# PE warm-up matmuls in the attention phase: longer bursts in the opening steps and a new burst in the closing step

A Trainium2 kernel in raw Bass, reviewed for correctness before it was run.

## The reference

~~~python
import numpy as np
import jax
import jax.numpy as jnp
def _softmax(x, axis=-1):
    return jax.nn.softmax(x, axis=axis)
def _gelu(x):
    return jax.nn.gelu(x, approximate=True)
def _silu(x):
    return jax.nn.silu(x)
def _sigmoid(x):
    return jax.nn.sigmoid(x)
def _layernorm(x, axis=-1, eps=1e-05):
    m = jnp.mean(x, axis=axis, keepdims=True)
    v = jnp.var(x, axis=axis, keepdims=True)
    return (x - m) / jnp.sqrt(v + eps)
def _scatter_add(tgt, idx, src, axis=0):
    return tgt.at[idx].add(src)
def _segment_sum(src, seg, n):
    return jax.ops.segment_sum(src, seg, n)
kernel_name = 'mk_audio_tower_d1_tok_audfeat1024_r4_4cb25a'
def setup_inputs(seed: int=0):
    np.random.seed(seed)
    _w = jnp.asarray
    def _rec_inputs():
        import jax
        import jax.numpy as jnp
        _rk = jax.random.key(seed)
        x = -0.000125008 + 0.999885 * jax.random.normal(jax.random.fold_in(_rk, 1), (32, 375, 256), jnp.float32)
        return x
    x = _rec_inputs()
    def _L0_tok_setup():
        import jax, jax.numpy as jnp
        import numpy as np
        H = 32
        DECAY = 0.9
        key = jax.random.key(seed)
        ks = jax.random.split(key, 6)
        B, T, D = (8, 1024, 256)
        x = jax.random.normal(ks[0], (B, T, D), dtype=jnp.float32)
        s = 1.0 / np.sqrt(D)
        Wv = jax.random.normal(ks[1], (D, D), dtype=jnp.float32) * s
        bv = jax.random.normal(ks[2], (D,), dtype=jnp.float32) * s
        Wo = jax.random.normal(ks[3], (D, D), dtype=jnp.float32) * s
        bo = jax.random.normal(ks[4], (D,), dtype=jnp.float32) * s
        w = jnp.asarray(DECAY ** np.arange(H), dtype=jnp.float32)
        decay_w = w / jnp.sum(w)
        return {'x': x, 'Wv': Wv, 'bv': bv, 'Wo': Wo, 'bo': bo, 'decay_w': decay_w}
    _L0_tok_all = _L0_tok_setup()
    _L0_tok_in = {k: v for k, v in _L0_tok_all.items() if k in ('Wv', 'bv', 'Wo', 'bo', 'decay_w')}
    del _L0_tok_all
    def _L0_attn_setup():
        import jax, jax.numpy as jnp
        import numpy as np
        D_MODEL = 256
        N_HEADS = 16
        HEAD_DIM = D_MODEL // N_HEADS
        key = jax.random.key(seed)
        ks = jax.random.split(key, 9)
        s = 1.0 / np.sqrt(D_MODEL)
        inp = {'x': jax.random.normal(ks[0], (4, 512, D_MODEL), dtype=jnp.float32), 'wq': jax.random.uniform(ks[1], (D_MODEL, D_MODEL), jnp.float32, -s, s), 'bq': jax.random.uniform(ks[2], (D_MODEL,), jnp.float32, -s, s), 'wk': jax.random.uniform(ks[3], (D_MODEL, D_MODEL), jnp.float32, -s, s), 'bk': jax.random.uniform(ks[4], (D_MODEL,), jnp.float32, -s, s), 'wv': jax.random.uniform(ks[5], (D_MODEL, D_MODEL), jnp.float32, -s, s), 'bv': jax.random.uniform(ks[6], (D_MODEL,), jnp.float32, -s, s), 'wo': jax.random.uniform(ks[7], (D_MODEL, D_MODEL), jnp.float32, -s, s), 'bo': jax.random.uniform(ks[8], (D_MODEL,), jnp.float32, -s, s)}
        return inp
    _L0_attn_all = _L0_attn_setup()
    _L0_attn_in = {k: v for k, v in _L0_attn_all.items() if k in ('wq', 'bq', 'wk', 'bk', 'wv', 'bv', 'wo', 'bo')}
    del _L0_attn_all
    def _L0_ffn_setup():
        import jax, jax.numpy as jnp
        import numpy as np
        HIDDEN = 256
        N_ROUTED = 16
        N_SHARED = 2
        TOP_K = 2
        MID_R = HIDDEN // 4
        MID_S = HIDDEN // 2
        key = jax.random.key(seed)
        ks = jax.random.split(key, 8)
        s = 0.02
        return {'x': jax.random.normal(ks[0], (2, 256, HIDDEN), dtype=jnp.float32), 'router_w': jax.random.normal(ks[1], (HIDDEN, N_ROUTED), dtype=jnp.float32) * s, 'wg_r': jax.random.normal(ks[2], (N_ROUTED, HIDDEN, MID_R), dtype=jnp.float32) * s, 'wu_r': jax.random.normal(ks[3], (N_ROUTED, HIDDEN, MID_R), dtype=jnp.float32) * s, 'wd_r': jax.random.normal(ks[4], (N_ROUTED, MID_R, HIDDEN), dtype=jnp.float32) * s, 'wg_s': jax.random.normal(ks[5], (N_SHARED, HIDDEN, MID_S), dtype=jnp.float32) * s, 'wu_s': jax.random.normal(ks[6], (N_SHARED, HIDDEN, MID_S), dtype=jnp.float32) * s, 'wd_s': jax.random.normal(ks[7], (N_SHARED, MID_S, HIDDEN), dtype=jnp.float32) * s}
    _L0_ffn_all = _L0_ffn_setup()
    _L0_ffn_in = {k: v for k, v in _L0_ffn_all.items() if k in ('router_w', 'wg_r', 'wu_r', 'wd_r', 'wg_s', 'wu_s', 'wd_s')}
    del _L0_ffn_all
    return {'x': x, 'L0_tok_Wv': _L0_tok_in['Wv'], 'L0_tok_bv': _L0_tok_in['bv'], 'L0_tok_Wo': _L0_tok_in['Wo'], 'L0_tok_bo': _L0_tok_in['bo'], 'L0_tok_decay_w': _L0_tok_in['decay_w'], 'L0_attn_wq': _L0_attn_in['wq'], 'L0_attn_bq': _L0_attn_in['bq'], 'L0_attn_wk': _L0_attn_in['wk'], 'L0_attn_bk': _L0_attn_in['bk'], 'L0_attn_wv': _L0_attn_in['wv'], 'L0_attn_bv': _L0_attn_in['bv'], 'L0_attn_wo': _L0_attn_in['wo'], 'L0_attn_bo': _L0_attn_in['bo'], 'L0_ffn_router_w': _L0_ffn_in['router_w'], 'L0_ffn_wg_r': _L0_ffn_in['wg_r'], 'L0_ffn_wu_r': _L0_ffn_in['wu_r'], 'L0_ffn_wd_r': _L0_ffn_in['wd_r'], 'L0_ffn_wg_s': _L0_ffn_in['wg_s'], 'L0_ffn_wu_s': _L0_ffn_in['wu_s'], 'L0_ffn_wd_s': _L0_ffn_in['wd_s']}
def reference(x, L0_tok_Wv, L0_tok_bv, L0_tok_Wo, L0_tok_bo, L0_tok_decay_w, L0_attn_wq, L0_attn_bq, L0_attn_wk, L0_attn_bk, L0_attn_wv, L0_attn_bv, L0_attn_wo, L0_attn_bo, L0_ffn_router_w, L0_ffn_wg_r, L0_ffn_wu_r, L0_ffn_wd_r, L0_ffn_wg_s, L0_ffn_wu_s, L0_ffn_wd_s):
    import jax
    import jax.numpy as jnp
    def _L0_tok_ref(x, Wv, bv, Wo, bo, decay_w):
        import jax, jax.numpy as jnp
        import numpy as np
        H = 32
        DECAY = 0.9
        B, T, D = x.shape
        Hlen = decay_w.shape[0]
        x_pad = jnp.pad(x, ((0, 0), (Hlen, 0), (0, 0)))
        kernel = jnp.broadcast_to(decay_w[:, None, None], (Hlen, 1, D))
        s = jax.lax.conv_general_dilated(x_pad, kernel, window_strides=(1,), padding='VALID', dimension_numbers=('NWC', 'WIO', 'NWC'), feature_group_count=D)
        attended = s @ Wv.T + bv * jnp.sum(decay_w)
        return attended @ Wo.T + bo
    def _L0_attn_ref(x, wq, bq, wk, bk, wv, bv, wo, bo):
        import jax, jax.numpy as jnp
        import numpy as np
        D_MODEL = 256
        N_HEADS = 16
        HEAD_DIM = D_MODEL // N_HEADS
        b, s, d = x.shape
        h, hd = (N_HEADS, HEAD_DIM)
        q = (x @ wq + bq).reshape(b, s, h, hd).transpose(0, 2, 1, 3)
        k = (x @ wk + bk).reshape(b, s, h, hd).transpose(0, 2, 1, 3)
        v = (x @ wv + bv).reshape(b, s, h, hd).transpose(0, 2, 1, 3)
        scores = jnp.einsum('bhqd,bhkd->bhqk', q, k) / jnp.sqrt(jnp.float32(hd))
        causal = jnp.tril(jnp.ones((s, s), dtype=bool))
        scores = jnp.where(causal, scores, -jnp.inf)
        weights = jax.nn.softmax(scores, axis=-1)
        attn = jnp.einsum('bhqk,bhkd->bhqd', weights, v)
        attn = attn.transpose(0, 2, 1, 3).reshape(b, s, d)
        return attn @ wo + bo
    def _L0_ffn_ref(x, router_w, wg_r, wu_r, wd_r, wg_s, wu_s, wd_s):
        import jax, jax.numpy as jnp
        import numpy as np
        HIDDEN = 256
        N_ROUTED = 16
        N_SHARED = 2
        TOP_K = 2
        MID_R = HIDDEN // 4
        MID_S = HIDDEN // 2
        orig_shape = x.shape
        flat = x.reshape(-1, orig_shape[-1])
        gs = jnp.einsum('td,ndm->tnm', flat, wg_s)
        us = jnp.einsum('td,ndm->tnm', flat, wu_s)
        out = jnp.einsum('tnm,nmd->td', jax.nn.silu(gs) * us, wd_s)
        logits = (flat @ router_w).astype(jnp.float32)
        probs = jax.nn.softmax(logits, axis=-1)
        weights, indices = jax.lax.top_k(probs, TOP_K)
        weights = weights / (weights.sum(axis=-1, keepdims=True) + 1e-09)
        weights = weights.astype(x.dtype)
        comb = jnp.sum(jax.nn.one_hot(indices, N_ROUTED, dtype=x.dtype) * weights[..., None], axis=1)
        g = jnp.einsum('td,edm->tem', flat, wg_r)
        u = jnp.einsum('td,edm->tem', flat, wu_r)
        h = jax.nn.silu(g) * u
        h = h * comb[:, :, None]
        out = out + jnp.einsum('tem,emd->td', h, wd_r)
        return out.reshape(orig_shape)
    h = _L0_tok_ref(x, L0_tok_Wv, L0_tok_bv, L0_tok_Wo, L0_tok_bo, L0_tok_decay_w)
    h = h + _L0_attn_ref(_layernorm(h, axis=-1), L0_attn_wq, L0_attn_bq, L0_attn_wk, L0_attn_bk, L0_attn_wv, L0_attn_bv, L0_attn_wo, L0_attn_bo)
    h = h + _L0_ffn_ref(_layernorm(h, axis=-1), L0_ffn_router_w, L0_ffn_wg_r, L0_ffn_wu_r, L0_ffn_wd_r, L0_ffn_wg_s, L0_ffn_wu_s, L0_ffn_wd_s)
    return h
_drawn_inputs = setup_inputs
def setup_inputs(seed=0):
    import zlib
    import numpy as np
    out = dict(_drawn_inputs(seed))
    spreads = {}
    factors = {'L0_attn_bq': 8.0,
     'L0_attn_bk': 8.0,
     'L0_ffn_router_w': 3.248,
     'L0_ffn_wg_r': 3.172,
     'L0_ffn_wu_r': 2.985,
     'L0_ffn_wd_r': 2.993}
    for name, (base, spread) in spreads.items():
        noise = np.random.default_rng([zlib.crc32(name.encode()), seed]).standard_normal(out[name].shape)
        drawn = base * np.exp(spread * noise) if base else spread * noise
        out[name] = jnp.asarray(drawn.astype(out[name].dtype))
    for name, factor in factors.items():
        out[name] = (out[name] * factor).astype(out[name].dtype)
    return out
~~~

## The kernel before

This version passed the check below.

Parts that the change does not touch are left out, as marked.

~~~python
from contextlib import ExitStack
import concourse.bass as bass
from concourse import mybir
F32 = mybir.dt.float32
F32R = mybir.dt.float32r
BF16 = mybir.dt.bfloat16
I32 = mybir.dt.int32
U32 = mybir.dt.uint32
ALU = mybir.AluOpType
ACT = mybir.ActivationFunctionType
AX = mybir.AxisListType
P = 128
BANK = 512
EPS = 1e-5
MASKED = -3.0e38
class Shapes:
    def __init__(self, x, decay_w, wg_r, wg_s):
        self.B, self.S_in, self.D = x.shape
        self.TAPS = decay_w.shape[0]
        self.S = self.S_in + 1
        self.KC = self.D // P
        self.H = 16
# ... lines 23 to 56 left out
def attention_phase(nc, sem, sh, front, experts, h2_dram, x_sorted, y_sorted, pages_cleared,
                    x, tok_Wv, tok_bv, tok_Wo, tok_bo, decay_w, wq, bq, wk, bk, wv, bv, wo, bo):
    S, D, NT, T, B = sh.S, sh.D, sh.NT, sh.T, sh.B
    BAND = P + sh.TAPS
    GROUPS, UNITS = 4, 7
    CUT = [S - P * t for t in range(NT)]
    OFF = [0, CUT[0], CUT[0] + CUT[1]]
    PW = sum(CUT)
    ROWS = (0, P - 3 * sh.HD)
    MAX_ROW = P // 2 - 2
    SPAN = NT * P
    with ExitStack() as ctx:
        def sb(name, shape, dt=F32):
            return ctx.enter_context(nc.sbuf_tensor(name, shape, dt))
        bank = [ctx.enter_context(nc.psum_tensor(f"bank{i}", [P, BANK], F32)) for i in range(8)]
# ... lines 72 to 80 left out
        FILL = sh.PAGES * sh.PAGE * D // (B * P * 2)
# ... lines 82 to 173 left out
        taps_dram = nc.dram_tensor("taps_row", [1, P + BAND], F32, kind="Internal").ap()
# ... lines 175 to 178 left out
        with nc.Block() as block:
# ... lines 180 to 194 left out
            MIX_LOADS, QKV_LOADS, LATE_LOADS = 16 * 6, 16 * 5, 16 * 3
# ... lines 196 to 326 left out
        FIRST, LAST = -3, B
        LOOP_FROM, LOOPS = 1, (B - 6) // 2
        DENSE = 14
        class Step:
            def __init__(self, b, i, first_dense):
# ... lines 332 to 335 left out
                self.maxima = 0 <= self.real + 1 < B
                self.attend = 0 <= self.real < B
                self.finish = 0 <= self.real - 1 < B
                names = self.names(self.real)
                self.dense = {n: first_dense + k for k, n in enumerate(names)}
                self.after = first_dense + len(names)
            @staticmethod
            def names(b):
                mix, front, maxima, attend, finish = (0 <= b + d < B for d in (3, 2, 1, 0, -1))
                return (["hid0", "hid1"] * front + ["val0"] * maxima
                        + ["nT0", "nT1", "q0", "q1", "k0", "k1"] * front
                        + ["out0", "out1"] * finish + ["conv0", "conv1"] * mix + ["val1"] * maxima)
            def at(self, stage_shift, per, c):
                return (self.b + stage_shift) * per + c + self.i * (2 * per)
# ... lines 350 to 372 left out
                step_fn(s)
                at = s.after
        assert LOOP_FROM + 2 * LOOPS + 2 < B
        MAX_UNITS = [(0, (0, 1, 2, 3)), (1, (0, 1)), (1, (2, 3)), (2, (0,)), (2, (1,)), (2, (2,)), (2, (3,))]
        EXP_UNITS = [(2, (0, 1, 2, 3)), (1, (0, 1)), (1, (2, 3)), (0, (0,)), (0, (1,)), (0, (2,)), (0, (3,))]
        KEYS_OF = [P, 2 * P, S]
        LAST_UNIT = GROUPS * UNITS - 1
        assert LAST_UNIT % 3 == 0
        def max_bank(n):
            return bank_max[1 if n == LAST_UNIT else n % 3]
        def units_since_same_bank(n):
            return {0: 4, 1: 2, 2: 4, LAST_UNIT: 2}.get(n, 3)
        with nc.Block() as block:
            @block.tensor
            def _(eng):
                def open_bank(st, name):
                    par, k = st.product(name)
                    if st.dense[name] >= 2:
                        eng.wait_ge(dense_read, k - 1)
                    return bank_dense[par]
                def close(ins):
                    ins.then_inc(dense_done, 1)
                def split_product(out, pairs):
                    terms = [(a[i], m[j]) for a, m in pairs for i, j in ((0, 0), (0, 1), (1, 0))]
                    for n, (a, m) in enumerate(terms):
                        last = eng.matmul(out, a, m, start=(n == 0), stop=(n == len(terms) - 1),
                                          skip_group_check=True)
                    return last
                def split_rows(bank_, out, pairs, first):
                    terms = [(a[i], m[j]) for a, m in pairs for i, j in ((0, 0), (0, 1), (1, 0))]
                    for n, (a, m) in enumerate(terms):
                        last = eng.matmul(out, a, m, start=(first and n == 0), stop=(n == len(terms) - 1),
                                          skip_group_check=True)
                    return last
                def conv(st, j):
                    if j == 0:
                        eng.wait_ge(x_loaded[(st.b + 1) % 2], st.turn(3, 32, 32))
                    ps = open_bank(st, f"conv{j}")
                    xs = x_in[(st.b + 1) % 2]
                    for t in range(NT):
                        n = min(BAND, S - t * P)
                        kk = sh.T_in[t]
                        last = eng.matmul(ps[:, t * P:t * P + n], xs[0:kk, t, j * P:(j + 1) * P],
                                          band[0:kk, 0:n], start=(t == 0), stop=(t == NT - 1),
                                          skip_group_check=True)
                    close(last)
                def by_token(st, name, tiles, lhs, rhs):
                    ps = open_bank(st, name)
                    for n, t in enumerate(tiles):
                        tok = slice(t * P, t * P + T[t])
                        last = split_rows(ps, ps[0:T[t], n * D:(n + 1) * D],
                                          [([lhs[0][:, k, tok], lhs[1][:, k, tok]],
                                            [rhs[0][:, k, :], rhs[1][:, k, :]]) for k in range(2)], n == 0)
                    close(last)
                def hid_rows(st, n):
                    if n == 0:
                        eng.wait_ge(dense_read, st.read_before("conv1"))
                    by_token(st, f"hid{n}", [(0, 1), (2,)][n], mixed, w_mix)
                def normed_T(st, j):
                    ps = open_bank(st, f"nT{j}")
                    if j == 0:
                        eng.wait_ge(normed_done, st.at(2, NT, NT))
                    for t in range(NT):
                        last = eng.transpose(ps[:, t * P:t * P + T[t]], normed[0:T[t], t, j * P:(j + 1) * P],
                                             ident[0:T[t], 0:T[t]])
                    close(last)
                def query_key(st, name, j, w):
                    ps = open_bank(st, f"{name}{j}")
                    if name == "q" and j == 0:
                        par, k = st.product("nT1")
                        eng.wait_ge(dense_read, k + 1)
                    src = nT[st.b % 2]
                    close(split_product(ps[:, 0:S], [([w[0][:, k, j * P:(j + 1) * P], w[1][:, k, j * P:(j + 1) * P]],
                                                      [src[0][:, k, :], src[1][:, k, :]]) for k in range(2)]))
                def values(st, n):
                    by_token(st, f"val{n}", [(0, 1), (2,)][n], nT[(st.b + 1) % 2], w_v)
                def out_rows_(st, n):
                    if n == 0:
                        eng.wait_ge(attn_done, st.at(-1, 2, 2))
                    by_token(st, f"out{n}", [(0, 1), (2,)][n], attnT, w_o)
                def open_max(st, g, u):
                    n = g * UNITS + u
                    if u == 0 and g % 2 == 0:
                        eng.wait_ge(rows_loaded[(st.b + 1) % 2][g // 2], st.turn(1, 208, 208))
                    if not (st.b + 1 == 0 and isinstance(st.i, int) and n < 3):
                        eng.wait_ge(max_taken, st.at(1, GROUPS * UNITS, n + 1 - units_since_same_bank(n)))
                def scores_for_max(st, g, u, m):
                    ps = max_bank(g * UNITS + u)
                    t, heads = MAX_UNITS[u]
                    q, k = q_rows[(st.b + 1) % 2], k_rows[(st.b + 1) % 2]
                    w = KEYS_OF[t]
                    rows, slot = slice(64 * (g % 2), 64 * (g % 2) + 64), 4 * (g // 2) + heads[m]
                    last = eng.matmul(ps[0:T[t], m * w:(m + 1) * w], q[rows, slot, t * P:t * P + T[t]],
                                      k[rows, slot, 0:w], start=False, stop=(m == len(heads) - 1),
                                      skip_group_check=True)
                    if m == len(heads) - 1:
                        last.then_inc(max_scores, 1)
                def hide_later_keys(g, u):
                    ps = max_bank(g * UNITS + u)
                    t, heads = MAX_UNITS[u]
                    w, d, m = KEYS_OF[t], T[t], len(heads)
                    rows = slice(64 * (g % 2), 64 * (g % 2) + 64)
                    for h in (1, 0):
                        part, first = min(64, d - 64 * h), 64 * h
                        dst = ps[0:d, 0:m * w].rearrange("q (m w) -> q m w", w=w)[:, :, t * P + first:t * P + d]
                        group = slice(rows.start, rows.start + part)
                        eng.matmul(dst, own_row[group, h, 0:d], causal[group, h, 0:m, first:d],
                                   start=(h == 1), stop=False, skip_group_check=True)
                def open_exp(st, g, u):
                    n = g * UNITS + u
                    if u == 0 and g % 2 == 0:
                        eng.wait_ge(max_loaded[st.b % 2][g // 2], st.turn(0, 64, 64))
                    if not (st.b == 0 and isinstance(st.i, int) and n < 2):
                        eng.wait_ge(exp_done, st.at(0, GROUPS * UNITS, n - 1))
                def scores_for_exp(st, g, u, m):
                    ps = bank_exp[(g * UNITS + u) % 2]
                    t, heads = EXP_UNITS[u]
                    q, k = q_rows[st.b % 2], k_rows[st.b % 2]
                    w = CUT[t]
                    c, slot = 1 - g % 2, 4 * (g // 2) + heads[m]
                    last = eng.matmul(ps[0:T[t], m * w:(m + 1) * w],
                                      k[64 * c:64 * c + 64, slot, t * P:t * P + T[t]],
                                      q[64 * c:64 * c + 64, slot, t * P:S],
                                      start=(m == 0), stop=(m == len(heads) - 1), skip_group_check=True)
                    if m == len(heads) - 1:
                        last.then_inc(exp_scores, 1)
                def scores(st, g, u):
                    if st.maxima:
                        open_max(st, g, u)
                        hide_later_keys(g, u)
                    if st.attend:
                        open_exp(st, g, u)
                    for m in range(4):
                        if st.maxima and m < len(MAX_UNITS[u][1]):
                            scores_for_max(st, g, u, m)
                        if st.attend and m < len(EXP_UNITS[u][1]):
                            scores_for_exp(st, g, u, m)
                def products_with_values(st, g, shift, t):
                    par = (st.b + shift) % 2
                    e = 1 - g % 2
                    if g == 0 and t == 0:
                        eng.wait_ge(dense_read, st.read_before("val1"))
                    if t == 0 and not (st.b + shift == 0 and isinstance(st.i, int) and g == 0):
                        eng.wait_ge(odd_kept if g % 2 else even_kept, st.at(shift, 2, g // 2 + g % 2))
                    if t == 0:
                        eng.wait_ge(probs_masked, st.at(shift, GROUPS * NT, g * NT + NT))
                    kk = T[t]
                    for j in range(4):
                        last = eng.matmul(bank_pv[32 * j:32 * j + 32, t * P:S],
                                          val[par][0:kk, t, 4 * (g // 2) + j, 32 * e:32 * e + 32],
                                          probs[g % 2][0:kk, j, OFF[t]:OFF[t] + CUT[t]],
                                          start=(t == 0), stop=(t == NT - 1),
                                          tile_position=(0, 32 * j), skip_group_check=True)
                    if t == NT - 1:
                        last.then_inc(pv_done, 1)
                def spin(count):
                    for _ in range(count):
                        eng.matmul(bank_pv[:, 0:BANK], own_row[:, 0, :], causal[:, 0, :, :], start=True, stop=True)
                def step(st):
                    opening = isinstance(st.i, int)
                    for n in range(GROUPS * UNITS):
                        g, u = divmod(n, UNITS)
                        if opening and st.b == -2 and n == 9:
                            spin(12)
                        if opening and st.b in (-1, 0) and n == 6:
                            spin(6)
                        scores(st, g, u)
                        if n in (1, 2) and st.front:
                            hid_rows(st, n - 1)
                        if u == 4:
                            for t in range(NT):
                                if g == 0 and st.finish:
                                    products_with_values(st, 3, -1, t)
                                if g > 0 and st.attend:
                                    products_with_values(st, g - 1, 0, t)
                        if n == 7 and st.maxima:
                            values(st, 0)
                        if n == 9 and st.front:
                            normed_T(st, 0)
                            normed_T(st, 1)
                        if n in (13, 15) and st.front:
                            query_key(st, "q", (13, 15).index(n), w_q)
                        if n == 17 and st.front:
                            query_key(st, "k", 0, w_k)
                            query_key(st, "k", 1, w_k)
                        if n in (20, 22) and st.finish:
                            out_rows_(st, (20, 22).index(n))
                        if n in (24, 27) and st.mix:
                            conv(st, (24, 27).index(n))
                        if n == 27 and st.maxima:
                            values(st, 1)
                    if opening and st.b == -2:
                        spin(38)
                    if opening and st.b == 0:
                        eng.wait_ge(w_o_split, 1)
                run_steps(eng, step)
            @block.scalar
            def _(eng):
                def take_hi(st, name, dst, rows=P, bias=None):
                    par, k = st.product(name)
                    eng.wait_ge(dense_done, k + 1)
                    src = bank_dense[par][0:rows, 0:S]
                    if bias is None:
                        ins = eng.activation(dst, src, ACT.Copy)
                    else:
                        ins = eng.activation(dst, src, ACT.Identity, bias=bias)
                    ins.then_inc(dense_hi, 1)
                def normalise(st):
                    eng.wait_ge(shift_done, st.at(2, 1, 1))
                    for t in range(NT):
                        eng.activation(normed[0:T[t], t, :], hid[st.b % 2][0:T[t], t, :], ACT.Identity,
                                       bias=shift_by[0:T[t], t:t + 1], scale=rstd[0:T[t], t:t + 1])\
                            .then_inc(normed_done, 1)
                def keep(st, g, shift):
                    half, e = g // 2, 1 - g % 2
                    if not (isinstance(st.i, int) and st.b + shift == 0 and half == 0):
                        eng.wait_ge(joined, st.at(shift, 2, half))
                    eng.wait_ge(pv_done, st.at(shift, GROUPS, g + 1))
                    eng.activation(sum_of[e][:, :], bank_pv[:, 0:S], ACT.Copy, scale=strip_half[:, 1 - e:2 - e])
                    eng.activation(attn_of[e][:, :], bank_pv[:, 0:S], ACT.Copy, scale=strip_half[:, e:e + 1])\
                        .then_inc(odd_kept if e else even_kept, 1)
                def exps(st, g, u):
                    n = g * UNITS + u
                    if u == 0 and not (isinstance(st.i, int) and st.b == 0 and g < 2):
                        eng.wait_ge(pv_done, st.at(0, GROUPS, g - 1))
                    if isinstance(st.i, int) and st.b == 0 and (g, u) == (1, 0):
                        eng.wait_ge(w_o_split, 1)
                    eng.wait_ge(exp_scores, st.at(0, GROUPS * UNITS, n + 1))
                    t, heads = EXP_UNITS[u]
                    w = CUT[t]
                    first = heads[0]
                    eng.activation(probs[g % 2][0:T[t], first:first + len(heads), OFF[t]:OFF[t] + w],
                                   bank_exp[n % 2][0:T[t], 0:len(heads) * w].rearrange("k (m w) -> k m w", w=w),
                                   ACT.Exp).then_inc(exp_done, 1)
                def clear_pages(st, rows):
                    cleared = rows.rearrange("r d -> (r d)").rearrange("(b p a c) -> b p a c", b=B, p=P, a=2)
                    eng.dma_start(cleared[st.b + 2 * st.i],
                                  zeros[:, :].rearrange("p (a c) -> p a c", a=1).broadcast_to([P, 2, FILL]))\
                        .then_inc(pages_cleared, 16)
                def first_key_rows(st, half):
                    if half == 0:
                        _, k = st.product("k1")
                        eng.wait_ge(dense_read, k + 1)
                        eng.wait_ge(rows_cleared, 2)
                    for c in range(2):
                        for n, part in enumerate((0, 1, 0)):
                            eng.dma_start(k_rows[0][ROWS[c] + 16 * n:ROWS[c] + 16 * n + 16, 4 * half:4 * half + 4, :]
                                          .bitcast(F32),
                                          k_flat[part][64 * half:64 * half + 64, c, :].bitcast(F32)
                                          ).then_inc(rows_loaded[0][half], 16)
                def step(st):
                    opens = isinstance(st.i, int) and st.b == -2
                    for n in range(GROUPS * UNITS):
                        g, u = divmod(n, UNITS)
                        if opens and n in (20, 27):
                            first_key_rows(st, (20, 27).index(n))
                        if st.attend:
                            exps(st, g, u)
                        if n == 14 and st.attend:
                            clear_pages(st, x_sorted)
                        if n == 16 and st.attend:
                            clear_pages(st, y_sorted)
                        if n == 5 and st.finish:
                            keep(st, 3, -1)
                        if n == 7 and st.front:
                            normalise(st)
                        if st.front and n in (9, 10):
                            take_hi(st, f"nT{n - 9}", nT[st.b % 2][0][:, n - 9, :])
                        if n in (11, 18) and st.attend:
                            keep(st, (11, 18).index(n), 0)
                        if st.front and n == 13:
                            if not (isinstance(st.i, int) and st.b == -2):
                                for h in range(2):
                                    eng.wait_ge(rows_loaded[(st.b + 1) % 2][h], st.turn(1, 208, 208))
                        if st.front and n in (13, 15):
                            j = (13, 15).index(n)
                            take_hi(st, f"q{j}", q_flat[0][:, j, :], bias=bias_q[:, j:j + 1])
                        if st.front and n == 17:
                            for j in range(2):
                                take_hi(st, f"k{j}", k_flat[0][:, j, :], bias=bias_k[:, j:j + 1])
                        if st.mix and n in (25, 27):
                            j = (25, 27).index(n)
                            take_hi(st, f"conv{j}", mixed[0][:, j, :])
                        if n == 25 and st.attend:
                            keep(st, 2, 0)
                run_steps(eng, step)
            @block.vector
            def _(eng):
                HALF_1_AT = {10: (0, 1), 12: (2,), 14: (3,), 16: (4,)}
                HALF_0_AT = {21: (0,), 23: (1, 2), 25: (3,), 26: (4,)}
                HI = ["nT0", "nT1", "q0", "q1", "k0", "k1", "conv0", "conv1"]
                def take_lo(st, name, dst, hi, rows=P, bias=None):
                    par, k = st.product(name)
                    eng.wait_ge(dense_hi, st.hi_at + [m for m in HI if m in st.dense].index(name) + 1)
                    src = bank_dense[par][0:rows, 0:S]
                    if bias is None:
                        ins = eng.tensor_tensor(dst, src, hi.bitcast(F32), ALU.subtract)
                    else:
                        ins = eng.scalar_tensor_tensor(out=dst, in0=src, scalar=bias, in1=hi.bitcast(F32),
                                                       op0=ALU.add, op1=ALU.subtract)
                    ins.then_inc(dense_read, 1)
                def maxima(st, g, u):
                    n = g * UNITS + u
                    eng.wait_ge(max_scores, st.at(1, GROUPS * UNITS, n + 1))
                    t, heads = MAX_UNITS[u]
                    hf, e = g // 2, g % 2
                    w = KEYS_OF[t]
                    src = max_bank(n)[0:T[t], 0:len(heads) * w].rearrange("q (m w) -> q m w", w=w)
                    first = 4 * e + heads[0]
                    dst = neg_max[0:T[t], t, hf, first:first + len(heads)]
                    eng.tensor_reduce(dst, src, AX.X, ALU.max, negate=True).then_inc(max_taken, 1)
                def turn_maxima(st, half, shift):
                    parts = max_parts[half][:, :, 0:16].rearrange("q t (c s m) -> q t c s m", c=2, s=2)
                    whole = neg_max[:, :, half, :].rearrange("q t (c m) -> q t c m", c=2)
                    done = st.at(shift, 2, half + 1)
                    eng.wait_ge(max_taken, st.at(shift, GROUPS * UNITS, 2 * UNITS * (half + 1)))
                    eng.tensor_copy(parts[:, :, :, 0, :], whole).then_inc(max_hi, 1)
                    eng.wait_ge(max_hi, done)
                    eng.tensor_tensor(parts[:, :, :, 1, :], whole, parts[:, :, :, 0, :].bitcast(F32), ALU.subtract)\
                        .then_inc(max_lo, 1)
                    eng.wait_ge(max_lo, done)
                    eng.transpose(max_turned[half][:, :, :].rearrange("q t i -> q (t i)").bitcast(F32),
                                  max_parts[half][:, :, :].rearrange("q t i -> q (t i)").bitcast(F32)).then_inc(max_turns, 1)
                def hid_out(st, n):
                    par, k = st.product(f"hid{n}")
                    if n == 0 and not (isinstance(st.i, int) and st.b < 0):
                        eng.wait_ge(resid_done, st.at(0, NT, NT))
                    eng.wait_ge(dense_done, k + 1)
                    for m, t in enumerate([(0, 1), (2,)][n]):
                        last = eng.tensor_tensor(hid[st.b % 2][0:T[t], t, :], bank_dense[par][0:T[t], m * D:(m + 1) * D],
                                                 bias_mix[0:T[t], :], ALU.add)
                    last.then_inc(dense_read, 1)
                def norm_stats(st):
                    _, k = st.product("hid1")
                    eng.wait_ge(dense_read, k + 1)
                    for t in range(NT):
                        eng.bn_stats(stats[0:T[t], t, :], hid[st.b % 2][0:T[t], t, :]).then_inc(s_stats, 1)
                    for t in range(NT):
                        wait_alone(eng, s_stats, st.at(2, NT, t + 1), passed_dve)
                        eng.bn_aggr(moments[0:T[t], t, :], stats[0:T[t], t, :]).then_inc(moments_done, 1)
                def values(st, n):
                    par, k = st.product(f"val{n}")
                    if n == 0 and isinstance(st.i, int) and st.b == -1:
                        eng.wait_ge(val_cleared, 2)
                    eng.wait_ge(dense_done, k + 1)
                    for m, t in enumerate([(0, 1), (2,)][n]):
                        dst = val[(st.b + 1) % 2][0:T[t], t, :, :].rearrange("k a (q f) -> k a q f", q=4)[:, :, 0::3, :]
                        src = bank_dense[par][0:T[t], m * D:(m + 1) * D].rearrange("k (a e f) -> k a e f", e=2, f=16)
                        b = bias_v[0:T[t], :].rearrange("k (a e f) -> k a e f", e=2, f=16)
                        last = eng.tensor_tensor(dst, src, b, ALU.add)
                    last.then_inc(dense_read, 1)
                def out_sum(st, n):
                    if n == 0:
                        eng.wait_ge(resid_done, st.at(-1, NT, NT))
                        if not (isinstance(st.i, int) and st.b - 1 < 2):
                            eng.wait_ge(stored[(st.b - 1) % 2], st.turn(-3, 32, 32))
                    par, k = st.product(f"out{n}")
                    eng.wait_ge(dense_done, k + 1)
# ... lines 731 to 745 left out
                def step(st):
                    for n in range(GROUPS * UNITS):
                        g, u = divmod(n, UNITS)
                        if st.finish and n == 25:
                            out_sum(st, 1)
                        if st.mix and n == 26:
                            take_lo(st, "conv0", mixed[1][:, 0, :], mixed[0][:, 0, :])
                        if n == 19 and st.maxima:
                            turn_maxima(st, 0, 1)
                        if st.finish and n == 21:
                            out_sum(st, 0)
                        if st.maxima:
                            maxima(st, g, u)
                        if st.front and n == 2:
                            hid_out(st, 0)
                            hid_out(st, 1)
                            norm_stats(st)
                        if n == 4 and st.attend:
                            turn_maxima(st, 1, 0)
                        if st.maxima and n == 7:
                            values(st, 0)
                        if st.front and n in (9, 10):
                            j = n - 9
                            take_lo(st, f"nT{j}", nT[st.b % 2][1][:, j, :], nT[st.b % 2][0][:, j, :])
                        if st.finish and n in HALF_1_AT:
                            for piece in HALF_1_AT[n]:
                                gather_sums(st, 1, -1, piece)
# ... lines 773 to 775 left out
                        if st.front and n == 17:
                            for j in range(2):
                                take_lo(st, f"k{j}", k_flat[1][:, j, :], k_flat[0][:, j, :], bias=bias_k[:, j:j + 1])
                        if st.attend and n in HALF_0_AT:
                            for piece in HALF_0_AT[n]:
                                gather_sums(st, 0, 0, piece)
# ... lines 782 to 790 left out
                FULL_HI = len(HI)
# ... lines 792 to 797 left out
            def _(eng):
# ... lines 799 to 816 left out
                def normalise(st, half, shift):
                    if shift == 0:
                        if st.finish:
                            _, k = st.product("out1")
                            eng.wait_ge(dense_read, k + 1)
# ... lines 822 to 840 left out
                def residual(st):
                    par = (st.b + 1) % 2
                    eng.wait_ge(dense_read, st.read_before("hid1"))
                    if st.finish:
                        _, k = st.product("out1")
                        eng.wait_ge(dense_read, k + 1)
# ... lines 847 to 855 left out
                def step(st):
# ... lines 857 to 860 left out
                    for g in range(GROUPS):
                        if st.attend:
                            for t in reversed(range(NT)):
                                mask(st, g, t)
                        if g == 0 and st.finish:
                            join(st, 1, -1)
                        if g == 1 and st.finish:
                            normalise(st, 1, -1)
                        if g == 1 and st.attend:
                            join(st, 0, 0)
                        if g == 3 and st.maxima:
                            residual(st)
                    if st.attend:
                        normalise(st, 0, 0)
                run_steps(eng, step)
            @block.sync
            def _(eng):
# ... lines 878 to 890 left out
                def rows(st, half, name):
                    par = st.b % 2
                    flat, dst, order = (q_flat, q_rows, (0, 0, 1)) if name == "q" else (k_flat, k_rows, (0, 1, 0))
                    if half == 0:
                        _, k = st.product(f"{name}1")
                        wait_alone(eng, dense_read, k + 1, passed_sp)
                        if isinstance(st.i, int) and st.b < 0:
                            eng.wait_ge(rows_cleared, 2 * (st.b + 3))
                    if st.attend and name == "q":
                        eng.wait_ge(exp_done, st.at(0, GROUPS * UNITS, 2 * UNITS * (half + 1)))
                    for c in range(2):
# ... lines 902 to 935 left out
                def step(st):
                    if st.attend:
                        max_rows(st, 1, 0)
                    if isinstance(st.i, int) and st.real == B - 1:
# ... lines 940 to 944 left out
                    if st.maxima:
                        max_rows(st, 0, 1)
                    if st.finish:
                        store(st)
                    if st.mix:
# ... lines 950 to 970 left out
def routing_phase(nc, sem, sh, experts, routed, base, h2_dram, x_sorted, route_dram, page_dram):
    D, E, NS = sh.D, sh.E, sh.NS
    TOKENS = sh.B * sh.S
    TILES = 4
    PAGE = sh.PAGE
    GROUPS = -(-TOKENS // (TILES * P))
    FULL = TOKENS // (TILES * P)
    REST = (TOKENS - FULL * TILES * P) // P
    assert GROUPS == FULL + 1 and REST == 2
    UNROLL = 4
    LOOP_FROM, LOOPS = 2, 4
    LATE = LOOP_FROM + UNROLL * LOOPS
# ... lines 983 to 993 left out
    with ExitStack() as ctx:
        def sb(name, shape, dt=F32):
            return ctx.enter_context(nc.sbuf_tensor(name, shape, dt))
        bank = [ctx.enter_context(nc.psum_tensor(f"rbank{i}", [P, BANK], F32)) for i in range(8)]
# ... lines 998 to 1092 left out
        STATE, SLOT, WEIGHT, TOP = 13, 7, 5, 4
# ... lines 1094 to 1588 left out
class RoutedWeights:
# ... lines 1590 to 1598 left out
    def load(self, eng, piece):
        wg_r, wu_r, wd_r = self.sources
        MR = self.sh.MR
# ... lines 1602 to 1609 left out
def pages_phase(nc, sem, sh, routed, base, x_sorted, y_sorted, route_dram, page_dram, out_rows):
    D, E, MR = sh.D, sh.E, sh.MR
    FOURS = sh.PAGES // 4
    BATCHES = sh.B * sh.S // (2 * P)
    AHEAD, LAG = 5, 6
    USED = LAG + 2
    UNROLL = 4
    RING = 4
    LOOP_FROM, LOOPS = USED + 4, 8
# ... lines 1619 to 1634 left out
    with ExitStack() as ctx:
        def sb(name, shape, dt=F32):
            return ctx.enter_context(nc.sbuf_tensor(name, shape, dt))
        bank = [ctx.enter_context(nc.psum_tensor(f"pbank{i}", [P, BANK], F32)) for i in range(8)]
# ... lines 1639 to 1904 left out
def audio_tower(nc, x, tok_Wv, tok_bv, tok_Wo, tok_bo, decay_w, wq, bq, wk, bk, wv, bv, wo, bo,
                router_w, wg_r, wu_r, wd_r, wg_s, wu_s, wd_s, out):
    sh = Shapes(x, decay_w, wg_r, wg_s)
    def dram(name, shape, dt=F32):
        return nc.dram_tensor(name, shape, dt, kind="Internal").ap()
# ... lines 1910 to 1915 left out
    with ExitStack() as ctx:
        def sem(name):
            return ctx.enter_context(nc.semaphore(name))
        def sb(name, shape, dt=F32):
            return ctx.enter_context(nc.sbuf_tensor(name, shape, dt))
        pages_cleared = sem("pages_cleared")
        experts = SharedWeights(sh, sb, sem, router_w, wg_s, wu_s, wd_s)
        with ExitStack() as first_use:
            front = [[first_use.enter_context(nc.sbuf_tensor(f"{name}_{part}", [P, 2, sh.S], F32R))
# ... lines 1925 to 1933 left out
_INS = ['x', 'L0_tok_Wv', 'L0_tok_bv', 'L0_tok_Wo', 'L0_tok_bo', 'L0_tok_decay_w', 'L0_attn_wq', 'L0_attn_bq',
        'L0_attn_wk', 'L0_attn_bk', 'L0_attn_wv', 'L0_attn_bv', 'L0_attn_wo', 'L0_attn_bo', 'L0_ffn_router_w',
        'L0_ffn_wg_r', 'L0_ffn_wu_r', 'L0_ffn_wd_r', 'L0_ffn_wg_s', 'L0_ffn_wu_s', 'L0_ffn_wd_s']
def kernel(**inputs):
# ... lines 1938 to 1943 left out
    for name in _INS:
        a = _np.ascontiguousarray(inputs[name])
        arrays[f"in_{name}_dram"] = a
        args.append(nc.dram_tensor(f"in_{name}_dram", a.shape, _mybir.dt.from_np(a.dtype), kind="ExternalInput").ap())
    batch, tokens, dim = inputs["x"].shape
    out = nc.dram_tensor("out_0_dram", (batch, tokens + 1, dim), F32, kind="ExternalOutput").ap()
# ... lines 1950 to 1953 left out
~~~

## The change

TensorE runs at half clock until it has been busy for a few microseconds, so the attention phase fills known idle stretches with throwaway matmuls through `spin`. The change lengthens the bursts in the opening steps: 6 to 8 before the scores work at `n == 6`, and 38 to 58 after step -2. It also adds a burst of 40 in the closing step, where no batch is left to attend and PE would otherwise idle until the last output projection. The dummy products go to `bank_pv`, whose contents are not needed at those times, so that the projections run on a warm array.

~~~diff
--- before.py
+++ after.py
@@ -534,9 +534,9 @@
                         g, u = divmod(n, UNITS)
                         if opening and st.b == -2 and n == 9:
                             spin(12)
                         if opening and st.b in (-1, 0) and n == 6:
-                            spin(6)
+                            spin(8)
                         scores(st, g, u)
                         if n in (1, 2) and st.front:
                             hid_rows(st, n - 1)
                         if u == 4:
@@ -554,16 +554,18 @@
                             query_key(st, "q", (13, 15).index(n), w_q)
                         if n == 17 and st.front:
                             query_key(st, "k", 0, w_k)
                             query_key(st, "k", 1, w_k)
+                        if n == 20 and st.finish and not st.attend:
+                            spin(40)
                         if n in (20, 22) and st.finish:
                             out_rows_(st, (20, 22).index(n))
                         if n in (24, 27) and st.mix:
                             conv(st, (24, 27).index(n))
                         if n == 27 and st.maxima:
                             values(st, 1)
                     if opening and st.b == -2:
-                        spin(38)
+                        spin(58)
                     if opening and st.b == 0:
                         eng.wait_ge(w_o_split, 1)
                 run_steps(eng, step)
             @block.scalar
~~~

## The check

The check is the build for the chip, then a run in the instruction-level simulator with its race detector on. The run must end, and the outputs must be finite and agree with the reference within bounds. The ways it can end:

A. it passes
B. a data race: two accesses to the same memory (SBUF, PSUM or DRAM) that nothing orders, a PSUM bank conflict among them
C. a semaphore race: a wait that different increments can meet, or an increment or clear that is not ordered with a wait and can change what the wait sees
D. deadlock or hang: instructions wait on each other for ever, whether the build finds the cycle, the simulator stops, or the run times out
E. NaN or inf turns up in an output or on the way
F. wrong values: finite, but they differ from the reference by more than the check allows
G. a read of memory that was never written or still holds another tile's data, or an access out of bounds
H. the build refuses the kernel: no space, an operand or instruction that the hardware rules do not allow, or a check of the builder such as low-precision accumulation
I. the chip stops the program with an error

## The review, before the run

**What `spin` touches.** It issues `eng.matmul(bank_pv[:, 0:BANK], own_row[:, 0, :], causal[:, 0, :, :], start=True, stop=True)`. It reads two constants that `hide_later_keys` already uses, and overwrites the whole `bank_pv` bank. It neither waits nor increments. Its safety therefore depends on no live data or pending read of `bank_pv` at the point of call. The other user on PE is `products_with_values`, and the reader is ScalarE's `keep`.

**Opening bursts.**
- Steps -2 and -1 have neither `attend` nor `finish`, so nobody uses `bank_pv`. Going from 38 to 58 is only more time. Safe.
- In step 0 the burst at `n == 6` precedes the first `products_with_values(st, 0, 0, t)`, which runs at g = 1, u = 4, so n = 11. `finish` is false, so `keep(st, 3, -1)` does not run. That first product starts with `start=(t == 0)`. Safe with 8 as with 6.

**New closing burst, `if n == 20 and st.finish and not st.attend`.** `finish` needs 0 <= real-1 < B and `not attend` needs real outside 0..B-1, so only real = B = 32 qualifies. The loop covers steps 1 to 26, and this step is unrolled after it.

PE in that step:
- n = 4: `products_with_values(st, 3, -1, t)` for three tiles. The last matmul does `last.then_inc(pv_done, 1)`, bringing it to 31*4+4 = 128.
- n = 5 to 19: `scores` emits nothing because `maxima` and `attend` are false. `hid_rows`, `normed_T` and `query_key` need `front`, and `values` needs `maxima`. No instruction and no wait is emitted.
- n = 20: 40 matmuls into `bank_pv`. Only afterwards does `out_rows_` reach `eng.wait_ge(attn_done, ...)`.

The position n = 20 suggests time has passed, but on PE the burst comes directly behind the last value product.

ScalarE in that step runs `keep(st, 3, -1)`. It waits for `joined`, then `eng.wait_ge(pv_done, ...)` for 128. It then reads `bank_pv[:, 0:S]` twice, into `sum_of[0]` and `attn_of[0]`, and increments `even_kept` to 64 on the second read. Each read covers 376 columns.

Nothing orders those two reads before the burst. PE's last related wait, at t = 0 of group 3, is for `odd_kept`, which covers the reads of group 2. In earlier batches the read of group 3 is protected by the next batch's group 0, which waits for `even_kept`. After batch 31 there is no next batch, so that wait is never emitted. The `attn_done` wait would imply the reads are over, but it stands after the burst.

Timing gives no cover. The first dummy matmul can issue as soon as the last product has issued, while ScalarE has still to see `pv_done`. Forty matmuls of 512 columns last microseconds, spanning both reads. This is a PE write against a ScalarE read of the same bank and partitions. The Trainium skill's PSUM page calls that a collision, which the chip reports as an error without stalling either engine. If it went unseen, group 3's sums and products for batch 31 would be replaced by mask products.

A wait for `even_kept` at 2*32 = 64 before the burst, or moving it behind the `attn_done` wait, would close it.

**Other checks.**
- Semaphores: the change adds no increment or wait, so counts are unchanged and no cycle appears.
- Build: the matmul has the same form and operands as in the passing version, and 512 fp32 columns fill one bank.
- Uninitialised reads: `own_row` and `causal` have been in use since the opening steps.
- `bank_dense`: not touched by the burst, so `out_rows_` is only delayed.

Least trust: `spin(40)` at n = 20 of the last step.

A 3%, B 89%, C 1%, D 1%, E 2%, F 3%, G 0.5%, H 0.3%, I 0.2%.

Forecast: B.

## The result

The version failed with a data race.

~~~text
PsumBankConflict: PSUM bank conflict (core 0): Activation READ(bank5) and the earlier PE WRITE(bank5) both use PSUM bank 5, partitions 0-31, and nothing orders them: the earlier instruction is PE instruction #9373 and engine Activation is only synchronized with PE instructions through #9371. Two engines may not access one 2048-byte PSUM bank within the same 32-partition quadrant at the same time, reads included and whether or not their bytes overlap (here partitions 0-127 on PE and 0-127 on Activation): the bank is one single-ported RAM per partition and the hardware does not arbitrate. On trn2 the NEFF runs to completion and NRT reports TRAINIUM_NC_ERROR_TYPE_PSUM_COLLISION (NRT_EXEC_COMPLETED_WITH_ERR, code 1004), a colliding read can return corrupted data and a colliding Activation or DVE write is mostly dropped; measured for every pairing of a PE write, an Activation read or write and a DVE read or write in one block, clean across quadrants and across banks. Order the two with a semaphore wait, or put them on different banks. (neuron-cc's scheduler fences such pairs, in a pass concourse does not run; Tile serializes the accesses to each PSUM bank.)
Prior Instruction I-3606 :  PE Matmult out=[dt.float32@bank5_set:[[512, 128], [1, 512]]] in=[dt.bfloat16@causal_set:[[1024, 128], [1, 512]], dt.bfloat16@own_row_set:[[256, 128], [1, 128]]] start_tensor_calc=True stop_tensor_calc=True tile_size=(128, 128) tile_position=(0, 0) 
Current Instruction I-4684 : ACT Activation wait:S[pv_done]>=128 out=[dt.float32@sum_of_even_set:[[376, 128], [1, 376]]] in=[dt.float32@bank5_set:[[512, 128], [1, 376]], 0, dt.float32@strip_half_set+1:[[2, 128], [1, 1]], 0] func=ActivationFunctionType.Copy 
~~~

## The repair

A later version passed the same check. Against the failing version:

~~~diff
--- before.py
+++ after.py
@@ -550,19 +550,20 @@
                         if n == 9 and st.front:
                             normed_T(st, 0)
                             normed_T(st, 1)
                         if n in (13, 15) and st.front:
                             query_key(st, "q", (13, 15).index(n), w_q)
                         if n == 17 and st.front:
                             query_key(st, "k", 0, w_k)
                             query_key(st, "k", 1, w_k)
                         if n == 20 and st.finish and not st.attend:
-                            spin(40)
+                            eng.wait_ge(even_kept, st.at(-1, 2, 2))
+                            spin(26)
                         if n in (20, 22) and st.finish:
                             out_rows_(st, (20, 22).index(n))
                         if n in (24, 27) and st.mix:
                             conv(st, (24, 27).index(n))
                         if n == 27 and st.maxima:
                             values(st, 1)
                     if opening and st.b == -2:
                         spin(58)
                     if opening and st.b == 0:
~~~

## Why

**The fault.** The failing version adds this to PE's `step`:

`if n == 20 and st.finish and not st.attend:` / `spin(40)`

`spin` writes all 512 columns of `bank_pv` with `eng.matmul(bank_pv[:, 0:BANK], own_row[:, 0, :], causal[:, 0, :, :], start=True, stop=True)`. It contains no wait. The condition holds only in the closing step, where `real` is 32: batch 31 is still to be finished and no batch is left to attend.

**Order on PE in that step.**
- At n = 4, `products_with_values(st, 3, -1, t)` runs for the three tiles. Its last matmul raises `pv_done` to 31*4 + 4 = 128.
- From there to n = 20, apart from the opening bursts, which belong to steps -2, -1 and 0, every call is guarded by `maxima`, `attend` or `front`, all false. PE is given no instruction and no wait.
- At n = 20 the dummy matmuls start, ahead of the `attn_done` wait in `out_rows_`.

**Order on ScalarE.** `keep(st, 3, -1)` waits for `pv_done` at 128. It then reads `bank_pv[:, 0:S]` into `sum_of[0]`, and again into `attn_of[0]`. The second read raises `even_kept`.

`pv_done` orders these reads after the products. Nothing orders the later dummy writes after the reads. PE's last related wait, at t = 0 of group 3, is on `odd_kept`, which covers the reads of group 2. In earlier batches the next batch's group 0 waits for `even_kept`; batch 31 has no successor.

**The tool's message.** The reader is the Activation with `wait:S[pv_done]>=128` that writes `sum_of_even_set` from `bank5_set` over 376 columns. This is the first read in `keep`. The writer has `causal_set` and `own_row_set` as inputs and 512 columns of `bank5_set` as output, so it is a dummy matmul. Activation is synchronized with PE only through #9371, and the write is #9373. That agrees with #9371 being the last value product, but the printed text does not identify #9371 or #9372.

**The repair.** `eng.wait_ge(even_kept, st.at(-1, 2, 2))` removes the fault. Its value is (32 - 1)*2 + 2 = 64. `even_kept` rises twice per batch, for groups 1 and 3, so 64 is reached only when group 3 of batch 31 has been kept. The increment sits on the second of ScalarE's two reads, and ScalarE's queue is in order, so both reads are over. This is a real order between the engines and not merely a way to quiet the check.

`spin(26)` in place of `spin(40)` has no part in the cure. Even one unordered dummy matmul writes the bank while the reads may be pending. The longer opening bursts, `spin(8)` and `spin(58)`, have nothing to do with the fault either: the repair leaves them as they were, and that version passed.

**Not settled.** The wait with `spin(40)` kept was not run, nor was `spin(26)` without the wait. Why the count fell is not shown. What output values the failing version would have produced is not shown, since the check stopped at the conflict.

## On a chip

It can fail there: the Trainium skill's PSUM page says the hardware does not arbitrate a TensorE write against a ScalarE read of the same bank and quadrant, so if the two meet, the run completes with error 1004 and the read can return wrong data. By the code, dummy writes that land before the reads would also replace batch 31's group 3 products, even with no access in the same cycle. No run on a chip is shown, so whether the timing would meet there is not settled.

## The review in hindsight

The review named the line, the two engines and the letter. The deciding step was to list what PE actually issues between n = 4 and n = 20 of the closing step: "No instruction and no wait is emitted." It then asked which wait normally protects group 3's read and found that it belongs to the next batch: "After batch 31 there is no next batch, so that wait is never emitted." The first repair it proposed, a wait for `even_kept` at 64 before the burst, is in the version that passed, which also cut the burst to 26.

One statement goes further than the printed code. "The `attn_done` wait would imply the reads are over" rests on the lines that raise `attn_done`, which are left out above. Its second proposal, to move the burst behind that wait, is therefore plausible but not run.

## What to carry to other kernels

A warm-up matmul is a real write of PSUM, here of a whole bank, so it needs the same order after the bank's last reader as any real product. When such work is added to a closing step, look for the wait that protects the buffer in the steady state: it may sit in the next trip's first use, which the last trip does not have. A slot number in unrolled code gives no distance in time when the guards empty the slots between; list the instructions the engine really issues there.
